# A change to a kernel

A Trainium2 kernel in raw Bass. Each change is traced through the code before it is run; then its result is given, and at the end why.

## The inputs

From the reference program:

~~~python
kernel_name = 'mk_adaln_d2_jaxref_r4_48ee40'
~~~

The reference program's inputs, by name, type and shape:

~~~text
L0_attn_x: float32 [4, 1024, 256]
L0_attn_w_qkv: float32 [768, 256]
L0_attn_w_conv1: float32 [256]
L0_ffn_Wr: float32 [48, 256]
L0_ffn_W1: float32 [48, 4, 256, 256]
L0_ffn_b1: float32 [48, 4, 256]
L0_ffn_W2: float32 [48, 4, 256, 64]
L0_ffn_b2: float32 [48, 4, 64]
L0_c: float32 [4, 256]
L0_wmod: float32 [256, 1536]
L1_attn_Wq: float32 [256, 16, 64]
L1_attn_Wk: float32 [256, 16, 64]
L1_attn_Wv: float32 [256, 16, 64]
L1_attn_Wo: float32 [16, 64, 256]
L1_attn_proj: float32 [64, 64]
L1_attn_W1: float32 [256, 1024]
L1_attn_b1: float32 [1024]
L1_attn_W2: float32 [1024, 256]
L1_attn_b2: float32 [256]
L1_attn_ln1_g: float32 [256]
L1_attn_ln1_b: float32 [256]
L1_attn_ln2_g: float32 [256]
L1_attn_ln2_b: float32 [256]
L1_ffn_W1: float32 [256, 1024]
L1_ffn_b1: float32 [1024]
L1_ffn_quantum_phases: float32 [1024]
L1_ffn_quantum_weights_real: float32 [1024]
L1_ffn_quantum_weights_imag: float32 [1024]
L1_ffn_W2: float32 [1024, 256]
L1_ffn_b2: float32 [256]
L1_c: float32 [4, 256]
L1_wmod: float32 [256, 1536]
~~~

## The kernel

This version passes the check below. Parts that the changes do not touch are left out, as marked.

~~~python
from contextlib import ExitStack
import concourse.bass as bass
from concourse import mybir
ALU = mybir.AluOpType
ACT = mybir.ActivationFunctionType
AX = mybir.AxisListType
F32 = mybir.dt.float32
F32R = mybir.dt.float32r
I32 = mybir.dt.int32
U32 = mybir.dt.uint32
P = 128
B, N, D = 4, 1024, 256
T = B * N
NT = T // P
TB = N // P
KD = D // P
G = 4
GT = G * P
NG = NT // G
E, S, M = 48, 4, 256
KS = D // S
CAP = int(1.5 * T / E)
H, DH, MF = 16, 64, 64
HD = H * DH
CH = HD // P
# ... lines 26 to 30 left out
DN = float(DH) ** -0.25
# ... lines 32 to 37 left out
    def __init__(self, eng, sem, base=0):
        self.eng, self.sem, self.base, self.n = eng, sem, base, 0
    def start(self, base):
        self.base, self.n = base, 0
    def mark(self, ins):
        self.n += 1
        ins.then_inc(self.sem, 1)
    def sync(self):
        self.eng.wait_ge(self.sem, self.base + self.n)
# ... lines 47 to 54 left out
    def sb(self, name, shape, dt=F32):
        return self.ctx.enter_context(self.nc.sbuf_tensor(name, shape, dt))
    def ps(self, name, shape, dt=F32):
        return self.ctx.enter_context(self.nc.psum_tensor(name, shape, dt))
    def sem(self, name):
        handle = self.nc.alloc_semaphore(name=name)
        self.signals.append(handle)
        return handle
# ... lines 63 to 77 left out
SHIFT_A, GAIN_A, SHIFT_B, GAIN_B = range(4)
FIRST_TILES, SECOND_TILES, FRONT_UPDATES = 2 * TB, 3 * TB // 2, 2 * G
def front(nc, mk, g, a):
    with ExitStack() as ctx:
# ... lines 82 to 84 left out
        wmod, rows = t.sb("wmod", [P, 2, KD, 6 * D]), t.sb("rows", [B, 2, 6, D])
# ... lines 86 to 93 left out
        pT, probe, sums = t.sb("pT", [P, KD]), t.sb("probe", [P, KD, 2 * B]), t.sb("probe_sums", [P, 2 * B])
        dot, moved, coef, pair = t.sb("dot", [P, NT]), t.sb("moved", [P, NT]), t.sb("coef", [P, NT]), t.sb("pair", [P, 2, NT])
        totals, offset, mixT = t.sb("totals", [P, 2 * B]), t.sb("mix_offset", [P, KD, B]), t.sb("mixT", [P, KD, B])
        keys, small, attnT = t.sb("keys", [B, D]), t.sb("small", [B, 4]), t.sb("attnT", [P, KD, B])
        peak, peak_row, peak_diag, inv = t.sb("peak", [P, B]), t.sb("peak_row", [B, 1]), t.sb("peak_diag", [B, B]), t.sb("inv_sum", [P, B])
# ... lines 99 to 129 left out
        peak_ready, peak_turned, diag_ready, peaks_done, shifted, score_exp = (
# ... lines 131 to 137 left out
        with nc.Block() as block:
# ... lines 139 to 194 left out
            def _(pool):
# ... lines 196 to 208 left out
                for b in range(B):
                    tiles = slice(b * TB, (b + 1) * TB)
# ... lines 211 to 229 left out
            def _(dve):
                v = Steps(dve, own)
                def statistics(b):
                    tiles = slice(b * TB, (b + 1) * TB)
# ... lines 234 to 514 left out
TOP = 8
PHASES = 3
EP = E // PHASES
LISTS = P // EP
AHEAD, STARTS, ROUND_SLOTS, COUNTS_AT = 8, (0, 0, 12), (0, 4, 8), (0, 8, 24)
HALF = P // 2
# ... lines 521 to 529 left out
def expert_choice(nc, mk, g, a):
    with ExitStack() as ctx:
# ... lines 532 to 540 left out
        sums = g.expert_sums
# ... lines 542 to 553 left out
        with ExitStack() as c3:
# ... lines 555 to 557 left out
            hT = t.sb("hT", [P, 2, KD, GT])
# ... lines 559 to 563 left out
            z_ready, turned, hT_ready, back_done, h_ready = (mk.sem("ec_z"), mk.sem("ec_turned"), mk.sem("ec_hT"), mk.sem("ec_back"),
# ... lines 565 to 567 left out
            h_out = [mk.sem("ec_h_out0"), mk.sem("ec_h_out1")]
            with nc.Block() as block:
# ... lines 570 to 625 left out
                def _(act):
# ... lines 627 to 634 left out
                    def modulate(n):
# ... lines 636 to 638 left out
                        for k in range(KD):
                            last = act.activation(hT[:, n % 2, k, :], tp[:, n % 2, k, :], ACT.Identity,
                                                  scale=g.modT[:, GAIN_B, k, n // 2:n // 2 + 1], bias=g.modT[:, SHIFT_B, k, n // 2:n // 2 + 1])
# ... lines 642 to 702 left out
        with ExitStack() as c2:
            t = Maker(nc, c2)
            XG, LEAD = 8, 5
            slot = t.sb("slot", [P, XG, 1], U32)
# ... lines 707 to 716 left out
            picks, topT, order, kept = t.sb("picks", [P, 2, HALF]), t.sb("topT", [P, HALF]), t.sb("order", [HALF, 2, P]), t.sb("kept", [HALF, P])
# ... lines 718 to 724 left out
            total, by_total, inv = t.sb("list_total", [P, 1]), t.sb("by_total", [P, EP]), t.sb("inv_total", [P, EP])
            w_turned = t.sb("w_turned", [P, CH, D])
            features = t.sb("features", [P, P])
# ... lines 728 to 735 left out
            added = [mk.sem("added_even"), mk.sem("added_odd")]
# ... lines 737 to 748 left out
            edge_ready, top_exp, counted, ranked, shifted, gathered, indexed, valued, weighed = (
                mk.sem("edge_ready"), mk.sem("top_exp"), mk.sem("top_counted"), mk.sem("top_ranked"), mk.sem("list_shifted"),
                mk.sem("list_gathered"), mk.sem("top_indexed"), mk.sem("list_valued"), mk.sem("list_weighed"))
            with nc.Block(no_gpsimd_drain=True) as block:
# ... lines 753 to 899 left out
                def _(dve):
                    v = Steps(dve, own)
                    def rounds(p, first, count):
                        for n in range(first, first + count):
                            cols = slice(n * TOP, (n + 1) * TOP)
# ... lines 905 to 1047 left out
                    dve.sem_inc(shifted, 1)
# ... lines 1049 to 1051 left out
                    dve.sem_inc(valued, 1)
                    rounds(1, 0, AHEAD)
                    weights(0)
                    def key_low(i, k):
                        dve.wait_ge(key_w_high, i + 1)
                        dve.tensor_tensor(g.key_w[i][1][:, k], g.key_raw[i][:, k], g.key_w[i][0][:, k].bitcast(F32), ALU.subtract).then_inc(key_w_low, 1)
                    for e in range(E):
# ... lines 1059 to 1064 left out
                        for p in range(1, PHASES):
# ... lines 1066 to 1083 left out
                            if e == COUNTS_AT[p] + 2:
                                move(moved, 3, 4)
                                dve.sem_inc(shifted, 1)
# ... lines 1087 to 1090 left out
                            if e == COUNTS_AT[p] + 4:
                                move(moved_w, 4, 3)
                                dve.sem_inc(valued, 1)
# ... lines 1094 to 1105 left out
                def _(pe):
# ... lines 1107 to 1129 left out
                    def join_indices(p):
                        pe.wait_ge(shifted, p + 1)
                        pe.matmul(pick_ps[:, 1, 0:EP], moved[:, 1, :], by_expert[:], start=True, stop=True).then_inc(gathered, 1)
                    def join_weights(p):
                        pe.wait_ge(valued, p + 1)
                        pe.matmul(pick_ps[:, 0, 16:16 + EP], moved_w[:, 1, :], by_expert[:], start=True, stop=True)
                        pe.matmul(pick_ps[:, 0, 32:32 + EP], g.ones[:], by_total[:], start=True, stop=True).then_inc(weighed, 1)
                    def turn(e):
                        pe.wait_ge(xg_in[e % XG], 16 * (e // XG + 1))
                        for k in range(KD):
                            last = pe.transpose(x_ps[:, e % 2, k * P:(k + 1) * P], xg[:, e % XG, k::KD], g.ident[:])
                        last.then_inc(turned, 1)
# ... lines 1142 to 1196 left out
                    pe.matmul(fold_ps[:, 512:512 + D], g.ones[:], w2_part[:], start=True, stop=True).then_inc(elu_consts, 1)
# ... lines 1198 to 1242 left out
                        back(e)
        mk.clear_signals()
KV_RING = 3
# ... lines 1246 to 1251 stand in the diff
TURN_STEP = G - 2
def split_products(pe, out, x, w, cols, start, stop):
    pe.matmul(out, x[0], w[0][:, cols], start=start, stop=False)
    pe.matmul(out, x[0], w[1][:, cols], start=False, stop=False)
    return pe.matmul(out, x[1], w[0][:, cols], start=False, stop=stop)
def project_tile(pe, out, hT, w, j):
    for half in range(2):
        cols = slice(half * 512, (half + 1) * 512)
        for k in range(KD):
            x = [part[:, k, j * P:(j + 1) * P] for part in hT]
            last = split_products(pe, out[:, cols], x, [part[:, k, :] for part in w], cols, k == 0, k == KD - 1)
    return last
def key_ring_order():
    order = []
# ... lines 1266 to 1278 stand in the diff
    with ExitStack() as ctx:
        t = Maker(nc, ctx)
# ... lines 1281 to 1287 stand in the diff
        st, mv, var, rstd = t.sb("k_st", [P, G, 6]), t.sb("k_mv", [P, G, 2]), t.sb("k_var", [P, G]), t.sb("k_rstd", [P, G])
        acc, ring = t.ps("k_acc", [P, KD, HD]), t.ps("k_ring", [P, 2, HD])
        slot = lambda u: ring[:, u % 2, :]
        landing = lambda n: hT[0][:, n % 2].bitcast(F32).rearrange("p k (i d) -> p (k i) d", i=2)
        first_landing = f.wide[:, 1, 0, :].rearrange("p (j d) -> p j d", j=G)
        first_turn = acc[:].rearrange("p k (i n) -> p (k i) n", i=2)[:, :, 0:D].rearrange("p j (k n) -> p j k n", k=KD)
        first_sum = t.sb("k_first_sum", [P, G, KD])
        next_raw = [dash[:, NG % 2, KD * i:KD * (i + 1), :] for i in range(2)]
        w_high, w_low = mk.sem("kw_high"), mk.sem("kw_low")
        tile_in = [mk.sem(f"k_tile_in{j}") for j in range(G)]
        tile_var, tile_rstd, tile_h, tile_turned, tile_high, tile_low = (mk.sem("k_tile_var"), mk.sem("k_tile_rstd"), mk.sem("k_tile_h"),
                                                                         mk.sem("k_tile_turned"), mk.sem("k_tile_high"), mk.sem("k_tile_low"))
        summed = mk.sem("k_group_summed")
        first_in, second_in = [mk.sem(f"sum0_in{i}") for i in range(KV_RING)], [mk.sem(f"sum1_in{i}") for i in range(2)]
        var_ready, rstd_ready, h_ready, h_out = mk.sem("k_var_ready"), mk.sem("k_rstd_ready"), mk.sem("k_h_ready"), [mk.sem(f"k_h_out{i}") for i in range(KV_RING)]
        turned, turn_high, turn_low = mk.sem("k_turned"), mk.sem("k_turn_high"), mk.sem("k_turn_low")
# ... lines 1304 to 1312 stand in the diff
        peak_line = lambda n: slot(use["peak", n])[0:1, 0:P]
        peak_column = lambda n: slot(use["peak", n])[:, P:P + 1]
        freed = {"turn": turn_low, "key": squared, "dash": shifted, "total": total_used, "peak": peak_all}
        with nc.Block() as block:
            @block.sync
            def _(sp):
                def load(n):
# ... lines 1320 to 1326 stand in the diff
                        sp.wait_ge(dash_done, (n - 1) * G)
                    sp.dma_start(landing(n), rows(g.expert_sums[1])).then_inc(second_in[n % 2], 16)
                for j in range(G):
                    sp.dma_start(hk[:, 0, j, :], g.expert_sums[0][j * P:(j + 1) * P, :]).then_inc(tile_in[j], 16)
                load(1)
                for n in range(NG):
                    if 2 <= n + 1 < NG:
                        load(n + 1)
                    if n:
                        sp.wait_ge(h_ready, n)
# ... lines 1337 to 1346 stand in the diff
                for i in range(KV_RING):
                    sp.wait_ge(h_out[i], 16 * len(range(i, NG, KV_RING)))
            @block.gpsimd
            def _(pool):
# ... lines 1351 to 1353 left out
                def group_sums(n):
                    h, x = hk[:, n], g.x[:, n * G:(n + 1) * G, :]
# ... lines 1356 to 1360 left out
                    pool.wait_ge(summed, 2)
                    pool.tensor_tensor(x, x, h, ALU.add).then_inc(summed, 1)
# ... lines 1363 to 1379 stand in the diff
                power(1)
# ... lines 1381 to 1387 stand in the diff
                def both_sums(n):
                    h = hk[:, n % KV_RING]
                    b = n // 2
                    dve.wait_ge(first_in[n % KV_RING], 16 * len(range(n % KV_RING or KV_RING, n + 1, KV_RING)))
# ... lines 1392 to 1394 left out
                def join(n):
                    rows = g.x[:, n * G:(n + 1) * G, :]
                    v(dve.tensor_tensor(rows, rows, hk[:, n % KV_RING], ALU.add))
# ... lines 1398 to 1408 left out
                def tile_rows(j):
# ... lines 1410 to 1412 left out
                    dve.scalar_tensor_tensor(h, h, rstd[:, j:j + 1], mod[:, 0, SA, :], ALU.mult, ALU.add).then_inc(tile_h, 1)
                def tile_turned_low(j):
                    dve.wait_ge(tile_high, j + 1)
                    high, low = (part[:, 0, :, j * P:(j + 1) * P] for part in hT)
                    dve.tensor_tensor(low, first_turn[:, j], high.bitcast(F32), ALU.subtract).then_inc(tile_low, 1)
                def rows(n):
# ... lines 1419 to 1425 left out
                    dve.tensor_tensor(h, h, mod[:, b:b + 1, SA, :].to_broadcast([P, G, D]), ALU.add).then_inc(h_ready, 1)
                def turned_low(n):
                    dve.wait_ge(turn_high, n)
                    part = [x[:, n % 2] for x in hT]
                    dve.tensor_tensor(part[1], slot(use["turn", n]).rearrange("p (k n) -> p k n", k=KD), part[0].bitcast(F32),
                                      ALU.subtract).then_inc(turn_low, 1)
                def weights_low(i, source):
                    dve.wait_ge(w_high, i - 1)
# ... lines 1434 to 1444 stand in the diff
                                      half_diag[:, j, :].unsqueeze(2).to_broadcast([P, H, MF]), ALU.subtract).then_inc(shifted, 1)
                def group_peak(n):
                    v.sync()
                    dve.reduce_max(tile_peak[:], row_peak[:], AX.X).then_inc(peak_part, 1)
                def peak_of_row(n):
                    dve.wait_ge(peak_turned, n + 1)
                    dve.reduce_max(peak_row[:], peak_line(n), AX.X).then_inc(peak_rowed, 1)
                def refer(n):
                    b = n // 2
                    so_far = f.peak[:, b:b + 1]
                    dve.wait_ge(peak_spread, n + 1)
                    v(dve.tensor_copy(g.pool_max[:], peak_column(n)))
# ... lines 1457 to 1463 stand in the diff
                        v(dve.tensor_copy(neg_peak[:], so_far))
                        v(dve.tensor_tensor(so_far, so_far, g.pool_max[:], ALU.max))
                        v(dve.tensor_tensor(ratio[:], neg_peak[:], so_far, ALU.subtract))
# ... lines 1467 to 1474 stand in the diff
                        out = f.sums[:, b, k, :]
                        if n % 2 == 0:
                            last = dve.tensor_copy(out, acc[:, k, :])
# ... lines 1478 to 1490 stand in the diff
                tile_rows(0)
                tile_statistics(1)
# ... lines 1493 to 1499 left out
                tile_statistics(3)
                diag(0)
# ... lines 1502 to 1525 stand in the diff
                                statistics(1)
                            elif n < 0 and j == 2:
                                rows(1)
                            elif n < 0:
                                pass
                            elif j == 0:
                                both_sums(n + 2)
                            elif j == 1:
                                join(n + 2)
                                statistics(n + 2)
# ... lines 1536 to 1545 stand in the diff
                    act.wait_ge(turned, n)
                    for k in range(KD):
                        out, rows = hT[0][:, n % 2, k, :], slot(use["turn", n])[:, k * GT:(k + 1) * GT]
                        if n < NG:
                            last = act.activation(out, rows, ACT.Copy, accum_out=f.h_sum[:, n, k:k + 1])
                        else:
                            last = act.activation(out, rows, ACT.Copy)
# ... lines 1553 to 1561 stand in the diff
                        if n % 2:
                            act.activation(ratio[:], ratio[:], ACT.Exp)
# ... lines 1564 to 1569 stand in the diff
                        last = act.activation(hT[0][:, 0, k, j * P:(j + 1) * P], first_turn[:, j, k], ACT.Copy, accum_out=first_sum[:, j, k:k + 1])
                    last.then_inc(tile_high, 1)
                for j in range(G):
                    act.dma_start(first_landing[:, j, :], g.expert_sums[1][j * P:(j + 1) * P, :]).then_inc(tile_in[j], 16)
                tile_turned_high(0)
                for n in range(-1, NG):
                    for j in range(G):
                        if n + 1 < NG:
                            square((n + 1) * G + j)
                        if n < 0 and j + 1 < G:
                            tile_turned_high(j + 1)
                        if n >= 0 and j < 2:
# ... lines 1582 to 1587 stand in the diff
                    act.activation(w[i][0][:], next_raw[i], ACT.Copy).then_inc(w_high, 1)
                turned_high(NG)
            @block.tensor
            def _(pe):
                def take(u):
                    if u >= 2:
                        kind, i = order[u - 2]
                        pe.wait_ge(freed[kind], i if kind == "turn" else i + 1)
                def tile_turn(j):
                    pe.wait_ge(tile_h, j + 1)
                    for k in range(KD):
                        last = pe.transpose(first_turn[:, j, k], hk[:, 0, j, k * P:(k + 1) * P], g.ident[:])
                    last.then_inc(tile_turned, 1)
                def turn(n):
                    u = use["turn", n]
                    if n < NG:
                        pe.wait_ge(h_ready, n)
                    else:
                        pe.wait_ge(rows_in, 16)
                    take(u)
                    for k in range(KD):
                        for j in range(G):
                            last = pe.transpose(slot(u)[:, k * GT + j * P:k * GT + (j + 1) * P], hk[:, n % KV_RING, j, k * P:(k + 1) * P],
                                                g.ident[:])
                    last.then_inc(turned, 1)
                def project(kind, i, done):
                    n, u = i // G, use[kind, i]
                    if n == 0:
                        pe.wait_ge(tile_low, i + 1)
                    elif i % G == 0:
# ... lines 1618 to 1643 stand in the diff
                    take(use["peak", n])
                    pe.matmul(peak_line(n), tile_peak[:], g.ident[:], start=True, stop=True).then_inc(peak_turned, 1)
                def spread_peak(n):
                    pe.wait_ge(peak_rowed, n + 1)
                    pe.matmul(peak_column(n), g.ones[0:1, :], peak_row[:], start=True, stop=True).then_inc(peak_spread, 1)
# ... lines 1649 to 1677 stand in the diff
def query_ring_order():
    order = []
    for s in range(-Q_AHEAD, NT):
        i = s + Q_AHEAD
        if i < NT:
            order += [("query", i), ("dash", i)]
            if i % G == TURN_STEP and i + G < NT:
                order.append(("turn", i // G + 1))
# ... lines 1686 to 1691 left out
def performer_queries(nc, mk, g, a, f):
    use, order = query_ring_order()
    with ExitStack() as ctx:
# ... lines 1695 to 1697 left out
        hT, w = f.hT, f.w
        e, prod, squares = f.wide[:, 0, 0:3, :], f.wide[:, 0, 3, :], f.wide[:, 1, 3, :]
        qnT = f.wide[:, 1, 0:2, :].rearrange("p i (c n) -> p i c n", c=CH)
        kv = f.wide[:, 1, 2, :].rearrange("p (c n) -> p c n", c=CH)
        half_diag, top, move = t.sb("q_half_diag", [P, 2, H]), t.sb("q_top", [P, H]), t.sb("q_shift", [P, H])
        total, inv = t.sb("q_total", [P, H]), t.sb("q_inv", [P, H])
# ... lines 1704 to 1706 left out
        slot = lambda u: ring[:, u % 2, :]
# ... lines 1708 to 1711 left out
        query_done, squared, dash_done, shifted, exp_done = (mk.sem("query_done"), mk.sem("query_squared"), mk.sem("q_dash_done"),
# ... lines 1713 to 1723 left out
        rows_turned, rows_high, rows_low, net_high, net_low = (mk.sem("q_rows_turned"), mk.sem("q_rows_high"), mk.sem("q_rows_low"),
# ... lines 1725 to 1727 left out
        with nc.Block() as block:
# ... lines 1729 to 1769 left out
            def _(dve):
                v = Steps(dve, own)
                def turned_low(n):
                    part = [x[:, n % 2] for x in hT]
                    dve.wait_ge(turn_high, n)
                    dve.tensor_tensor(part[1], slot(use["turn", n]).rearrange("p (k n) -> p k n", k=KD), part[0].bitcast(F32),
                                      ALU.subtract).then_inc(turn_low, 1)
# ... lines 1777 to 1781 left out
                def diag(i):
                    dve.wait_ge(squared, i + 1)
                    v.mark(dve.tensor_reduce(half_diag[:, i % 2, :], by_head(squares), AX.X, ALU.add))
                def shift(i):
                    ps = by_head(slot(use["dash", i]))
                    dve.wait_ge(dash_done, i + 1)
# ... lines 1788 to 1791 left out
                    dve.tensor_tensor(by_head(e[:, i % 3, :]), ps, move[:].unsqueeze(2).to_broadcast([P, H, MF]),
                                      ALU.subtract).then_inc(shifted, 1)
                def normalise(i):
                    row = e[:, i % 3, :]
                    dve.wait_ge(exp_done, i + 1)
# ... lines 1797 to 1817 left out
                def net_weights_low(k):
                    dve.wait_ge(net_high, k + 1)
                    dve.tensor_tensor(nf.w1[1][:, k], nf.raw[:, k], nf.w1[0][:, k].bitcast(F32), ALU.subtract).then_inc(net_low, 1)
                def net_turned_low():
                    for k in range(KD):
                        dve.wait_ge(rows_high, k + 1)
                        dve.scalar_tensor_tensor(nf.rowsT[1][:, k], slot(use["rows", 0])[:, k * GT:(k + 1) * GT], g.ln1_col[:, 0, k:k + 1],
                                                 nf.rowsT[0][:, k].bitcast(F32), ALU.mult, ALU.subtract).then_inc(rows_low, 1)
# ... lines 1826 to 1828 left out
                dve.sem_inc(alpha_in, 1)
# ... lines 1830 to 1860 left out
            def _(act):
                def turned_high(n):
                    act.wait_ge(turned, n)
                    act.activation(hT[0][:, n % 2], slot(use["turn", n]).rearrange("p (k n) -> p k n", k=KD), ACT.Copy).then_inc(turn_high, 1)
                def square(i):
                    act.wait_ge(query_done, i + 1)
                    if i:
                        act.wait_ge(shifted, i)
                    act.activation(squares, slot(use["query", i]), ACT.Square, scale=0.5 ** 0.5 * DN).then_inc(squared, 1)
                def exp(i):
                    act.wait_ge(shifted, i + 1)
                    act.activation(e[:, i % 3, :], e[:, i % 3, :], ACT.Exp).then_inc(exp_done, 1)
                def cross(i):
# ... lines 1874 to 1876 left out
                    act.activation(qnT[:, i % 2], turn_ps[:], ACT.Copy).then_inc(crossed_out, 1)
                def spread(b):
                    shaped = slot(use["kv", b]).rearrange("p (c n) -> p c n", c=CH)
# ... lines 1880 to 1897 left out
                def net_turned_high():
                    act.wait_ge(rows_turned, 1)
                    for k in range(KD):
                        act.activation(nf.rowsT[0][:, k], slot(use["rows", 0])[:, k * GT:(k + 1) * GT], ACT.Copy,
                                       scale=g.ln1_col[:, 0, k:k + 1]).then_inc(rows_high, 1)
# ... lines 1903 to 1929 left out
            def _(pe):
# ... lines 1931 to 1934 left out
                def turn(n):
                    u = use["turn", n]
                    pe.wait_ge(h_in[n % HQ], 16 * (n // HQ + 1))
                    take(u)
                    for k in range(KD):
                        for j in range(G):
                            last = pe.transpose(slot(u)[:, k * GT + j * P:k * GT + (j + 1) * P], hq[:, n % HQ, j, k * P:(k + 1) * P],
                                                g.ident[:])
                    last.then_inc(turned, 1)
# ... lines 1944 to 2015 left out
        self.rows, self.rowsT, self.raw, self.w1 = rows, rowsT, raw, w1
# ... lines 2017 to 2021 left out
    rows = at("ff_rows", [P, 2, G, D], SUMS_AT, F32)
# ... lines 2023 to 2034 left out
        f.sums = t.sb("kv_sums", [P, B, KD, HD])
        t.sb("w_parts", [P, 4 * KD * HD])
        f.w = g.key_w
        f.hT = (t.sb("hT_hi", [P, 2, KD, GT], F32R), t.sb("hT_lo", [P, 2, KD, GT], F32R))
        f.wide = t.sb("wide_rows", [P, 2, G, HD])
        f.peak, f.h_sum = t.sb("key_peak", [P, B]), t.sb("key_h_sum", [P, NG, KD])
# ... lines 2041 to 2053 left out
def ring_order():
    order = []
# ... lines 2056 to 2061 left out
def networks(nc, mk, keep, g, a, f, out):
    use = ring_order()
# ... lines 2064 to 2067 left out
    with ExitStack() as ctx:
# ... lines 2069 to 2074 left out
        rows, raw = nf.rows, nf.raw
# ... lines 2076 to 2088 left out
        part, b1, offset, angle = wave_tables(g)
# ... lines 2090 to 2093 left out
        slot = lambda u: ring[:, u % RINGS, :]
# ... lines 2095 to 2102 left out
        full, turn_high, ring_free, exp_done = mk.sem("ff_full"), mk.sem("ff_turn_high"), mk.sem("ff_ring_free"), mk.sem("ff_exp_done")
# ... lines 2104 to 2110 left out
        with nc.Block() as block:
# ... lines 2112 to 2135 left out
            def _(act):
# ... lines 2137 to 2155 left out
                def turned_high(n):
                    for i in range(KD):
                        scale = ln1_col[:, 0, i:i + 1] if is_elu(n) else gain_col[:, i, batch(n):batch(n) + 1]
# ... lines 2159 to 2253 left out
            def _(dve):
# ... lines 2255 to 2267 left out
                def turned_low(n):
                    for i in range(KD):
                        scale = ln1_col[:, 0, i:i + 1] if is_elu(n) else gain_col[:, i, batch(n):batch(n) + 1]
                        dve.wait_ge(turn_high, (n - 1) * KD + i + 1)
                        dve.scalar_tensor_tensor(rowsT[1][n % 2][:, i, :], slot(turn_use(n, i)), scale,
                                                 rowsT[0][n % 2][:, i, :].bitcast(F32), ALU.mult, ALU.subtract).then_inc(ring_free, 1)
                def weights_low(i):
                    dve.wait_ge(high_done, i)
                    dve.tensor_tensor(w1[i][1][:], raw[:], w1[i][0][:].bitcast(F32), ALU.subtract).then_inc(low_done, 1)
# ... lines 2277 to 2411 left out
            def _(pe):
# ... lines 2413 to 2415 left out
                def turn(n):
                    if n >= 2:
                        pe.wait_ge(rows_ready, n - 1)
                    for i in range(KD):
                        u = turn_use(n, i)
                        take(u)
                        for j in range(G):
                            last = pe.transpose(slot(u)[:, j * P:(j + 1) * P], rows[:, n % 2, j, i * P:(i + 1) * P], g.ident[:])
                        last.then_inc(full, 1)
                def up(n, c):
# ... lines 2426 to 2430 left out
                    for d in range(KD):
                        cols = slice(c * P, (c + 1) * P)
# ... lines 2433 to 2466 left out
def program(nc, a, out):
    with ExitStack() as ctx:
        mk = Maker(nc, ctx)
# ... lines 2470 to 2473 left out
        g.ident, g.flip, g.ones = mk.sb("ident", [P, P]), mk.sb("flip", [P, P]), mk.sb("ones", [P, P])
# ... lines 2475 to 2484 left out
        g.expert_sums = [nc.dram_tensor(f"expert_sum{i}_dram", (T, D), F32, kind="Internal").ap() for i in range(2)]
# ... lines 2486 to 2514 left out
~~~

## The check

Each version is built for the chip and then run in the instruction-level simulator with its race detector on. The run must end, and the outputs must be finite and agree with the reference within bounds. A version can fail by a data race, a semaphore race, a deadlock, NaN or inf, wrong values, a read of memory that it has not written, or a refusal by the build. The simulator fills memory that was never written with NaN and refuses most reads of bytes that still belong to an earlier tile.

## Change 1, to the kernel above

~~~diff
--- before.py
+++ after.py
@@ -1246,6 +1246,7 @@
 HQ = 3
 SLAB = KD * HD * 4
 SUMS_AT, WV_AT = 77056, 212704
+HK_AT, WIDE_AT = 200032, 158976
 ROWS_AT_STEP, WEIGHTS_AT_STEP = NT - 5, NT - 5
 TURN_AT_STEP = NT - 2
 Q_AHEAD = 2
@@ -1266,13 +1267,16 @@
     for n in range(-1, NG):
         for j in range(G):
             if n + 1 < NG:
-                order += [("key", (n + 1) * G + j), ("dash", (n + 1) * G + j)]
-        if n + 2 < NG or n + 1 == NG:
-            order.append(("turn", min(n + 2, NG)))
-        if n >= 0:
-            order.append(("total", n))
-        if n + 1 < NG:
-            order.append(("peak", n + 1))
+                order.append(("key", (n + 1) * G + j))
+            if n >= 0 and j == 0:
+                order.append(("peak", n))
+                if n:
+                    order.append(("total", n - 1))
+            if j == G - 1 and n + 2 < NG:
+                order.append(("turn", n + 2))
+            if n + 1 < NG:
+                order.append(("dash", (n + 1) * G + j))
+    order += [("turn", NG), ("total", NG - 1)]
     return {use: u for u, use in enumerate(order)}, order
 def performer_keys(nc, mk, g, a, f):
     use, order = key_ring_order()
@@ -1281,7 +1285,14 @@
         mod = g.modb[:].rearrange("p b (s d) -> p b s d", s=6)
         hk = t.sb("hk", [P, KV_RING, G, D])
         hT, w, dash = f.hT, f.w, f.wide
-        squares = t.sb("k_squares", [P, 2, HD])
+        squares = t.sb("k_squares", [P, HD])
+        hk_high = t.sb("hk_hi", [P, 2, G, D], F32R)
+        hk_low = nc.alloc_sbuf_tensor_at("hk_lo", [P, KV_RING, G, D], F32R, offset=HK_AT)
+        e_low = nc.alloc_sbuf_tensor_at("features_lo", [P, 2, G, HD], F32R, offset=WIDE_AT)
+        early_high = nc.alloc_sbuf_tensor_at("features_hi", [P, 2, HD], F32R, offset=SUMS_AT + 3 * SLAB)
+        def e_high(i):
+            n = i // G
+            return early_high[:, i % 2, :] if n < NG - 2 else hT[i % 2][:, n % 2].rearrange("p k n -> p (k n)")
         k_all = t.sb("k_all", [P, HD])
         half_diag, row_peak, tile_peak = t.sb("k_half_diag", [P, G, H]), t.sb("k_row_peak", [P, G]), t.sb("k_tile_peak", [P, 1])
         neg_peak, ratio = t.sb("k_neg_peak", [P, 1]), t.sb("k_ratio", [P, 1])
@@ -1304,9 +1315,11 @@
         key_done, squared, dash_done, shifted = mk.sem("key_done"), mk.sem("key_squared"), mk.sem("k_dash_done"), mk.sem("k_shifted")
         peak_part, peak_all, neg_ready, exp_done = (mk.sem("k_peak_part"), mk.sem("k_peak_all"),
                                                              mk.sem("k_neg_ready"), mk.sem("k_exp"))
-        added, all_ready, sums_done, total_done, sums_used, total_used = (
-            mk.sem("k_added"), mk.sem("k_all_ready"), mk.sem("k_sums_done"), mk.sem("k_total_done"), mk.sem("k_sums_used"),
+        added, all_ready, tile_summed, total_done, sums_used, total_used = (
+            mk.sem("k_added"), mk.sem("k_all_ready"), mk.sem("k_tile_summed"), mk.sem("k_total_done"), mk.sem("k_sums_used"),
             mk.sem("k_total_used"))
+        e_high_done, e_low_done, hk_high_done, hk_low_done, diag_done = (mk.sem("k_e_high"), mk.sem("k_e_low"), mk.sem("k_hk_high"),
+                                                                         mk.sem("k_hk_low"), mk.sem("k_diag_done"))
         own, next_in, rows_in = mk.sem("k_dve"), mk.sem("qw_in"), mk.sem("q_rows_in")
         peak_turned, peak_rowed, peak_spread = mk.sem("k_peak_turned"), mk.sem("k_peak_rowed"), mk.sem("k_peak_spread")
         peak_row = t.sb("k_peak_row", [1, 1])
@@ -1320,7 +1333,7 @@
                     def rows(part):
                         return part[n * GT:(n + 1) * GT, :].rearrange("(t p) d -> p t d", p=P)
                     if n >= KV_RING:
-                        sp.wait_ge(sums_done, n - KV_RING + 1)
+                        sp.wait_ge(tile_summed, (n - KV_RING + 1) * G)
                         sp.wait_ge(h_out[n % KV_RING], 16 * (n // KV_RING))
                     sp.dma_start(hk[:, n % KV_RING], rows(g.expert_sums[0])).then_inc(first_in[n % KV_RING], 16)
                     if n >= 2:
@@ -1337,10 +1350,10 @@
                     else:
                         sp.wait_ge(tile_h, G)
                     sp.dma_start(f.h_dram[n * GT:(n + 1) * GT, :].rearrange("(t p) d -> p t d", p=P), hk[:, n % KV_RING]).then_inc(h_out[n % KV_RING], 16)
-                sp.wait_ge(sums_done, NG - KV_RING + 1)
+                sp.wait_ge(tile_summed, (NG - KV_RING + 1) * G)
                 sp.wait_ge(h_out[NG % KV_RING], 16 * (NG // KV_RING))
                 sp.dma_start(hk[:, NG % KV_RING], f.h_dram[0:GT, :].rearrange("(t p) d -> p t d", p=P)).then_inc(rows_in, 16)
-                sp.wait_ge(sums_done, NG - 1)
+                sp.wait_ge(tile_summed, (NG - 1) * G)
                 sp.wait_ge(all_ready, NG - 1)
                 sp.dma_start(next_raw[0], a["L1_attn_Wq"].rearrange("(k p) h d -> p k (h d)", p=P)).then_inc(next_in, 16)
                 sp.dma_start(next_raw[1], f.folded[1].rearrange("(k p) n -> p k n", p=P)).then_inc(next_in, 16)
@@ -1363,17 +1376,19 @@
                 def tile_power(j):
                     pool.wait_ge(tile_var, j + 1)
                     rsqrt_rows(pool, rstd[:, j:j + 1], var[:, j:j + 1], g.minus_half, 1, tile_rstd)
-                def add_features(n):
-                    e = dash[:, n % 2]
+                def add_first(n):
                     pool.wait_ge(exp_done, n * G + 2)
                     if n:
                         pool.wait_ge(total_done, n)
-                    pool.tensor_tensor(k_all[:], e[:, 0, :], e[:, 1, :], ALU.add).then_inc(added, 1)
-                    tiles = G if n < NG - 1 else G - 1
-                    for j in range(2, tiles):
-                        pool.wait_ge(added, n * (G - 2) + j - 1)
-                        pool.wait_ge(exp_done, n * G + j + 1)
-                        pool.tensor_tensor(k_all[:], k_all[:], e[:, j, :], ALU.add).then_inc(added if j < tiles - 1 else all_ready, 1)
+                    pool.tensor_tensor(k_all[:], dash[:, n % 2, 0, :], dash[:, n % 2, 1, :], ALU.add).then_inc(added, 1)
+                def add_feature(n, j):
+                    pool.wait_ge(added, n * (G - 2) + j - 1)
+                    pool.wait_ge(exp_done, n * G + j + 1)
+                    pool.tensor_tensor(k_all[:], k_all[:], dash[:, n % 2, j, :], ALU.add).then_inc(added if j < G - 1 else all_ready, 1)
+                def feature_low(n, j):
+                    pool.wait_ge(e_high_done, n * G + j + 1)
+                    pool.tensor_tensor(e_low[:, n % 2, j, :], dash[:, n % 2, j, :], e_high(n * G + j).bitcast(F32),
+                                       ALU.subtract).then_inc(e_low_done, 1)
                 for j in range(G):
                     tile_power(j)
                 group_sums(1)
@@ -1381,7 +1396,14 @@
                 for n in range(NG):
                     if n + 2 < NG:
                         power(n + 2)
-                    add_features(n)
+                    add_first(n)
+                    if n < NG - 1:
+                        feature_low(n, 0)
+                        feature_low(n, 1)
+                    for j in range(2, G):
+                        add_feature(n, j)
+                        if n < NG - 1:
+                            feature_low(n, j)
             @block.vector
             def _(dve):
                 v = Steps(dve, own)
@@ -1434,11 +1456,15 @@
                     dve.tensor_tensor(w[i % 2][1][:], source[i % 2], w[i % 2][0][:].bitcast(F32), ALU.subtract).then_inc(w_low, 1)
                 def diag(i):
                     dve.wait_ge(squared, i + 1)
-                    v.mark(dve.tensor_reduce(half_diag[:, i % G, :], squares[:, i % 2, :].rearrange("p (h m) -> p h m", h=H), AX.X, ALU.add))
+                    v.mark(dve.tensor_reduce(half_diag[:, i % G, :], squares[:].rearrange("p (h m) -> p h m", h=H), AX.X, ALU.add))
+                    v.sync()
+                    dve.sem_inc(diag_done, 1)
                 def shift(i):
                     n, j = i // G, i % G
                     ps = slot(use["dash", i])
                     dve.wait_ge(dash_done, i + 1)
+                    if n >= 2:
+                        dve.wait_ge(tile_summed, i - 2 * G + 1)
                     v.sync()
                     v.mark(dve.reduce_max(row_peak[:, j:j + 1], ps, AX.X))
                     dve.tensor_tensor(dash[:, n % 2, j, :].rearrange("p (h m) -> p h m", h=H), ps.rearrange("p (h m) -> p h m", h=H),
@@ -1457,7 +1483,9 @@
                     dve.sem_inc(peak_all, 1)
                     if n:
                         dve.wait_ge(exp_done, n * G)
-                        dve.wait_ge(total_used, n)
+                    if n >= 2:
+                        dve.wait_ge(total_used, n - 1)
+                        dve.wait_ge(sums_used, KD * (n - 1))
                     if n % 2 == 0:
                         v(dve.tensor_copy(so_far, g.pool_max[:]))
                     else:
@@ -1467,8 +1495,7 @@
                     dve.tensor_scalar(neg_peak[:], so_far, -1.0, None, ALU.mult).then_inc(neg_ready, 1)
                 def add_sums(n):
                     b = n // 2
-                    total = slot(use["total", n])
-                    dve.wait_ge(sums_done, n + 1)
+                    dve.wait_ge(tile_summed, (n + 1) * G)
                     if n % 2:
                         dve.wait_ge(sums_used, KD * n)
                     for k in range(KD):
@@ -1478,13 +1505,28 @@
                         else:
                             last = dve.scalar_tensor_tensor(out, out, ratio[:], acc[:, k, :], ALU.mult, ALU.add)
                         last.then_inc(sums_used, 1)
+                def add_total(n):
+                    b = n // 2
+                    shaped = slot(use["total", n]).rearrange("p (i d) -> p i d", i=B)
                     dve.wait_ge(total_done, n + 1)
-                    shaped = total.rearrange("p (i d) -> p i d", i=B)
                     if n % 2 == 0:
                         dve.tensor_copy(f.ksum(b), shaped).then_inc(total_used, 1)
                     else:
                         dve.wait_ge(total_used, n)
                         dve.scalar_tensor_tensor(f.ksum(b), f.ksum(b), ratio[:], shaped, ALU.mult, ALU.add).then_inc(total_used, 1)
+                def rows_low(n):
+                    dve.wait_ge(hk_high_done, n + 1)
+                    dve.wait_ge(h_out[n % KV_RING], 16 * (n // KV_RING + 1))
+                    dve.tensor_tensor(hk_low[:, n % KV_RING], hk[:, n % KV_RING], hk_high[:, n % 2].bitcast(F32), ALU.subtract).then_inc(hk_low_done, 1)
+                def last_feature_low(j):
+                    n = NG - 1
+                    if j < G - 1:
+                        dve.wait_ge(added, n * (G - 2) + max(j, 1))
+                    else:
+                        dve.wait_ge(all_ready, NG)
+                    dve.wait_ge(e_high_done, n * G + j + 1)
+                    dve.tensor_tensor(e_low[:, n % 2, j, :], dash[:, n % 2, j, :], e_high(n * G + j).bitcast(F32),
+                                      ALU.subtract).then_inc(e_low_done, 1)
                 tile_sums(0)
                 tile_statistics(0)
                 tile_sums(1)
@@ -1502,24 +1544,26 @@
                 shift(0)
                 tile_rows(3)
                 tile_turned_low(2)
-                for n in range(-1, NG):
-                    if n >= 1:
-                        add_sums(n - 1)
-                    if n >= 0:
-                        refer(n)
-                    if n + 1 == NG:
-                        for i in range(2, 4):
-                            weights_low(i, next_raw)
-                        turned_low(NG)
-                        continue
+                for n in range(-1, NG - 1):
                     for j in range(G):
                         i = (n + 1) * G + j
                         if i:
                             diag(i)
+                        if j == 0 and n >= 0:
+                            refer(n)
+                            if n:
+                                add_total(n - 1)
+                        if j == G - 1 and n + 2 < NG:
+                            turned_low(n + 2)
+                        if i:
                             shift(i)
                         if i == 1:
                             tile_turned_low(3)
                             v.mark(dve.tensor_reduce(f.h_sum[:, 0, :], first_sum[:].rearrange("p j k -> p k j"), AX.X, ALU.add))
+                        if j == 0 and n >= 0:
+                            rows_low(n)
+                        if j == 1 and n >= 1:
+                            add_sums(n - 1)
                         if n + 2 < NG:
                             if n < 0 and j == 1:
                                 dve.wait_ge(summed, 3)
@@ -1536,10 +1580,18 @@
                             elif j == 2:
                                 rows(n + 2)
                     group_peak(n + 1)
-                    if n + 2 < NG:
-                        turned_low(n + 2)
                     peak_of_row(n + 1)
+                refer(NG - 1)
+                add_total(NG - 2)
+                rows_low(NG - 1)
+                add_sums(NG - 2)
+                for j in range(G):
+                    last_feature_low(j)
+                for i in range(2, 4):
+                    weights_low(i, next_raw)
+                turned_low(NG)
                 add_sums(NG - 1)
+                add_total(NG - 1)
             @block.scalar
             def _(act):
                 def turned_high(n):
@@ -1553,9 +1605,9 @@
                     last.then_inc(turn_high, 1)
                 def square(i):
                     act.wait_ge(key_done, i + 1)
-                    if i >= 2:
-                        act.wait_ge(shifted, i - 1)
-                    act.activation(squares[:, i % 2, :], slot(use["key", i]), ACT.Square, scale=0.5 ** 0.5 * DN).then_inc(squared, 1)
+                    if i:
+                        act.wait_ge(diag_done, i)
+                    act.activation(squares[:], slot(use["key", i]), ACT.Square, scale=0.5 ** 0.5 * DN).then_inc(squared, 1)
                 def exps(n, first, last):
                     if first == 0:
                         act.wait_ge(neg_ready, n + 1)
@@ -1564,6 +1616,22 @@
                     for j in range(first, last):
                         e = dash[:, n % 2, j, :]
                         act.activation(e, e, ACT.Exp, bias=neg_peak[:]).then_inc(exp_done, 1)
+                def feature_high(n, j):
+                    i = n * G + j
+                    act.wait_ge(exp_done, i + 1)
+                    if i >= 2:
+                        act.wait_ge(tile_summed, i - 1)
+                    if n >= NG - 2 and j == 0:
+                        act.wait_ge(dash_done, (n + 1) * G)
+                    act.activation(e_high(i), dash[:, n % 2, j, :], ACT.Copy).then_inc(e_high_done, 1)
+                def rows_high(n):
+                    if n:
+                        act.wait_ge(h_ready, n)
+                    else:
+                        act.wait_ge(tile_h, G)
+                    if n >= 2:
+                        act.wait_ge(tile_summed, (n - 1) * G)
+                    act.activation(hk_high[:, n % 2], hk[:, n % KV_RING], ACT.Copy).then_inc(hk_high_done, 1)
                 def tile_turned_high(j):
                     act.wait_ge(tile_turned, j + 1)
                     for k in range(KD):
@@ -1582,6 +1650,10 @@
                             exps(n, 2 * j, 2 * j + 2)
                         if j == G - 1 and n + 2 < NG:
                             turned_high(n + 2)
+                        if n >= 0:
+                            feature_high(n, j)
+                        if j == G - 1 and n + 1 < NG:
+                            rows_high(n + 1)
                 act.wait_ge(next_in, 32)
                 act.wait_ge(dash_done, NT)
                 for i in range(2):
@@ -1618,26 +1690,28 @@
                         pe.wait_ge(turn_low, n)
                     take(u)
                     project_tile(pe, slot(u), [x[:, n % 2] for x in hT], w[0 if kind == "key" else 1], i % G).then_inc(done, 1)
-                def sums(n, j, k):
+                def sums(i, k):
+                    n, j = i // G, i % G
                     if k == 0:
-                        pe.wait_ge(exp_done, n * G + j + 1)
-                    if j == 0 and n:
-                        pe.wait_ge(sums_used, KD * (n - 1) + k + 1)
+                        pe.wait_ge(e_low_done, i + 1)
+                    if j == 0:
+                        pe.wait_ge(hk_low_done, n + 1)
+                        if n:
+                            pe.wait_ge(sums_used, KD * (n - 1) + k + 1)
+                    rows = [hk_high[:, n % 2, j, k * P:(k + 1) * P], hk_low[:, n % KV_RING, j, k * P:(k + 1) * P]]
+                    features = [e_high(i), e_low[:, n % 2, j, :]]
                     for half in range(2):
                         cols = slice(half * 512, (half + 1) * 512)
-                        last = pe.matmul(acc[:, k, cols], hk[:, n % KV_RING, j, k * P:(k + 1) * P], dash[:, n % 2, j, cols],
-                                         start=(j == 0), stop=(j == G - 1))
-                    if j == G - 1 and k == KD - 1:
-                        last.then_inc(sums_done, 1)
+                        last = split_products(pe, acc[:, k, cols], rows, features, cols, j == 0, j == G - 1)
+                    if k == KD - 1:
+                        last.then_inc(tile_summed, 1)
                 def total(n):
                     u = use["total", n]
                     pe.wait_ge(all_ready, n + 1)
                     take(u)
                     for half in range(2):
                         cols = slice(half * 512, (half + 1) * 512)
-                        last = pe.matmul(slot(u)[:, cols], g.ones[:], k_all[:, cols], start=True, stop=(n < NG - 1))
-                        if n == NG - 1:
-                            last = pe.matmul(slot(u)[:, cols], g.ones[:], dash[:, n % 2, G - 1, cols], start=False, stop=True)
+                        last = pe.matmul(slot(u)[:, cols], g.ones[:], k_all[:, cols], start=True, stop=True)
                     last.then_inc(total_done, 1)
                 def peak_turn(n):
                     pe.wait_ge(peak_part, n + 1)
@@ -1649,29 +1723,30 @@
                 tile_turn(0)
                 for n in range(-1, NG):
                     for j in range(G):
-                        i = (n + 1) * G + j
+                        i, late = (n + 1) * G + j, n * G + j - 2
                         if n + 1 < NG:
                             project("key", i, key_done)
+                        if n < 0 and j + 1 < G:
+                            tile_turn(j + 1)
+                        if n >= 0 and j == 0:
+                            peak_turn(n)
+                        if j == G - 1 and n + 2 < NG:
+                            turn(n + 2)
+                        if late >= 0:
+                            sums(late, 0)
                         if n >= 0 and j == 0:
                             spread_peak(n)
-                        if n < 0 and j + 1 < G:
-                            tile_turn(j + 1)
-                        if n >= 0 and j:
-                            sums(n, j - 1, 0)
+                            if n:
+                                total(n - 1)
                         if n + 1 < NG:
                             project("dash", i, dash_done)
-                        if n >= 0 and j:
-                            sums(n, j - 1, 1)
-                    if n + 2 < NG:
-                        turn(n + 2)
-                    elif n + 1 == NG:
-                        turn(NG)
-                    if n >= 0:
-                        for k in range(KD):
-                            sums(n, G - 1, k)
-                        total(n)
-                    if n + 1 < NG:
-                        peak_turn(n + 1)
+                        if late >= 0:
+                            sums(late, 1)
+                turn(NG)
+                for i in range(NT - 2, NT):
+                    for k in range(KD):
+                        sums(i, k)
+                total(NG - 1)
         mk.clear_signals()
 def kv_step(b):
     return -1 if b == 0 else TB * b - 3
~~~

### Trace

1. The diff, in order.
- Constants `HK_AT`, `WIDE_AT` are added.
- `key_ring_order` is reordered: peak and total move to j=0, turn goes between key and dash.
- `squares` is halved. `hk_high` is a new 8192 B tile. `hk_low`, `e_low` and `early_high` go at fixed addresses, and `e_high(i)` selects `early_high` or `hT`.
- `sums_done` becomes the per-tile `tile_summed`. There are five new semaphores.
- SP waits are rescaled by G.
- Pool: `add_first`, `add_feature`, `feature_low`.
- DVE: `diag_done`, a new wait in `shift`, changed waits in `refer`, a split `add_total`, `rows_low`, `last_feature_low`, and a new loop and tail.
- ACT: `square` waits on `diag_done`; `feature_high` and `rows_high` are added.
- PE: three-product `sums`, two tiles late; `total` is simplified.

2. Do the fixed addresses hit what they should? From SUMS_AT 77056: `f.sums` is 32768 B, to 109824; w_parts 32768 to 142592; the two hT tiles 16384 to 158976, which is `WIDE_AT`; wide 32768 to 191744; peak 32 and h_sum 64 to 191840. `HK_AT` 200032 is 8192 further, in left-out lines. An independent check: the query tiles after the same point take 12288 for hq plus 128+64+64+64+64 = 384, giving 212704 = `WV_AT`. So hk starts at 200032, and `hk_low` and `e_low` lie exactly on hk and dash with the same shapes. Both subtractions are in place. `early_high` is at 101632..109824, the slab of `f.sums` for b=3.

3. Space: hk ends at 212320. Adding hk_high 8192, squares 4096 and k_all 4096 gives 228704. half_diag 256 gives 228960. row_peak, tile_peak, neg_peak and ratio, 32 each, give 229088. k_st 96, k_mv 32, var 32, rstd 32, first_sum 32 and peak_row 32 give 229344. The Trainium skill's SBUF page gives 224 KiB = 229376 physical; the sum ends 32 bytes below that. Its 16 KiB scratch is not at the top here, since the passing WV tile already reaches 220896. Fits, narrowly.

4. Ring order against PE. For n>=1, j=0 PE issues key, `peak_turn`, `spread_peak`, `total(n-1)`, dash; j=3 issues key, turn, dash. The list has key, peak, total, dash and key, turn, dash. At n=-1, j=3 it is key3, turn1, dash3 on both sides. The tail is key31, dash31, peak7, total6, turn8, total7; PE matches.

5. In-place rows: who still reads hk[n%3] when `rows_low(n)` writes? ACT `rows_high` is closed by `hk_high_done`. The store is closed by `dve.wait_ge(h_out[n % KV_RING], 16 * (n // KV_RING + 1))`; store n+3 cannot start before h_ready n+3, later on DVE, so the count is unambiguous. PE turn(n) finished before `turned_low(n)`. The next load waits `tile_summed` (n-KV_RING+1)*G; for n=3 that is 4, the four tiles of group 0. For `hk_high[:, n % 2]`, `rows_high(2)` waits 4, group 0 summed.

6. In-place features: `feature_low(n, j)` follows `add_first` or `add_feature(n, j)` on Pool and itself reads the very bytes that it overwrites, and `e_high_done` means ACT has read the tile. Group 7 is on DVE: added reaches 15 after `add_first(7)`, 16 after j=2, and all_ready 8 after j=3. The waits are 15, 15, 16 and 8. `shift(8)` rewrites dash slot 0 tile 0 after `tile_summed` 1. These all match.

7. Can Pool's and DVE's increments of `e_low_done` mix? DVE runs `add_sums(6)` first, waiting `tile_summed` 28; sums(27) needed `e_low_done` 28. Pool's 28 are all in before DVE adds the 29th.

8. `e_high`: `feature_high(i)` waits `tile_summed` i-1, so sums(i-2), the last use of that parity, has completed, and `feature_low(i-2)` before it. From group 6 the home is hT[:, 0]; j=0 waits dash_done 28, so its projections are over. Group 7 uses hT[:, 1] after dash_done 32. `turned_high(8)` overwrites hT[0][:, 0] only after next_in 32, whose DMAs followed `tile_summed` 28. `turned_low(8)` follows turn_high. Slab b=3 is first written by `add_sums(6)`, after group 5's sums. Landing DMAs end with load(7), before hT[:, 1] is reused.

9. Does the startup cycle? `square(2)` now needs diag_done 2. DVE runs diag(1) before `tile_turned_low(3)`, which needs ACT's tile_high 4 issued after square(2). No cycle. `turned_low(1)` at j=3 needs h_ready 1 from `rows(1)` at j=2, and turn1's slot needs shifted 3, already done. Advances.

10. Middle trip, n=1. DVE at j=0 runs diag(8), refer(1), add_total(0), shift(8), rows_low(1), then `both_sums(3)`, which needs load(3), hence `tile_summed` 4, hence sums(3) at PE (1,1). Could PE be stuck behind DVE? key 9 needs total 0 used: add_total(0) came earlier. dash 9 needs dash 8 shifted: done. sums(3) needs e_low_done 4; Pool iteration 0 needs only `power(2)`, supplied at DVE (0,1), and ACT at (0,3). ACT's `feature_high(0,3)` waits sums(1), issued at PE (0,3). refer(1) needs spread_peak(1), after sums(2,0), which needs e_low_done 3. Clear.

11. `sums(4)` starts at PE (1,2): hk_low_done 2 from DVE (1,0), sums_used 1 and 2 from `add_sums(0)` at DVE (1,1), itself needing sums(3). This also keeps DVE and PE apart on the acc banks. `first_turn` shares acc, and sums(0) waits hk_low_done 1, after DVE's `tile_turned_low(3)`. ratio: refer(3) waits total_used 2 and sums_used 4, so both users of group 1's ratio are done.

12. Tail. rows_low(7) waits h_out[1] 48: stores 1, 4, 7. last_feature_low(0) lets sums(28) run; feature_high(7,2) needs 29, feature_high(7,3) needs 30, from sums(29) at PE (7,3). ACT then converts the weights; DVE has issued all four lows before `weights_low`. turn(8) waits rows_in (tile_summed 24, h_out[2] 32) and peak_all 8, all earlier. sums(30), sums(31) and total(7) follow; total's take is total_used 7. Nothing waits backwards.

13. Operands and arithmetic: stationary is [128,128] F32R, moving is 512 wide F32R within one bank, with start only on tile 0's first product and stop only on tile 3's last. high*high + high*low + low*high drops only low*low. `total` now covers all four tiles in k_all, and group 7's fourth is added by Pool. Pool touches no PSUM.

14. Weighing: no fault was found. The tightest points are the SBUF space, whose sum ends 32 bytes below the physical size, and the left-out 8192 B before hk, which `WV_AT` confirms. The riskiest access is `rows_low` overwriting hk while its store may be reading, closed by the `h_out` wait. A pass is forecast.

Verdict before the run: it passes the check (chance of passing: 83 in 100).

### Result

The version passed the check. It also gave the right result on a Trainium2 chip.

## Why change 1 passed

A near version failed with a data race:

~~~text
RaceCondition: Single-core race (core 0)
READ(wide_rows) without proper synchronization with prior op WRITE(wide_rows) which is Activation instruction #603, but this READ is only synchronized with Activation instructions through #602.
Prior Instruction I-7032 : ACT Activation wait:S[k_neg_ready]>=1 out=[dt.float32@wide_rows_set:[[8192, 128], [1, 1024]]] in=[dt.float32@wide_rows_set:[[8192, 128], [1, 1024]], dt.float32@k_neg_peak_set:[[1, 128], [1, 1]], 1, 0] func=ActivationFunctionType.Exp  update:S[k_exp]++1
[cut]
~~~

From that version to this one:

~~~diff
--- before.py
+++ after.py
@@ -1619,4 +1619,5 @@
                 def feature_high(n, j):
                     i = n * G + j
+                    act.wait_ge(exp_done, i + 1)
                     if i >= 2:
                         act.wait_ge(tile_summed, i - 1)
~~~

The easiest place to break is inside ACT. `exps` rewrites `dash` in place, and `feature_high` then reads the same bytes on the same engine. The passing version holds the read with `act.wait_ge(exp_done, i + 1)`, which counts the completed exponentials of tiles 0 to i.

The near version lacks only that line. Its message names a write of `wide_rows` by I-7032, an Exp waiting on `k_neg_ready` >= 1, and a read synchronized only through Activation #602, one short of #603. The message shown does not name the reader. It is likely `feature_high(0, 0)`: tiles 0 and 1 have no `tile_summed` wait, and for later tiles, j=3 apart, `tile_summed` at i-1 covers the sums up to tile i-2, not the exponential of tile i.

The deciding rule is that, off TensorE, program order on one engine does not make a compute instruction's written result visible to the next instruction. The message enforces it. The Trainium skill's VectorE page reports stale same-engine reads, including a ScalarE accumulator output used as the next `scale`. Its ScalarE page says back-to-back ACTIVATEs overlap by about 93 ns. Neither page measures this exact full-tile pair, and no chip run of the near version is shown. The passing version gave the right result there.

The trace in hindsight. The forecast was right, but its reasons miss the closest risk. Step 8 follows `feature_high` through `tile_summed` and `dash_done` and passes over `act.wait_ge(exp_done, i + 1)`. Step 14 names `rows_low` as the riskiest access instead.

The recounted values agree: 229344 of 229376 bytes, `added` at 15 and 16, `e_low_done` 28, `h_out` 48.

Steps 2 and 3 rest partly on left-out lines: the 8192 B before `hk`, the size of `hq`, and the tile at `WV_AT`. The pass settles that the kernel fits and that the ring order ends.

To carry over. When a change adds an ACT instruction that reads what an earlier ACT instruction wrote in SBUF, find a wait that covers that write for the same tile (its own completion count is the plainest), or an explicit drain or a draining barrier between the two. A wait on another engine's progress with an older tile does not cover it when no wait behind that progress covers the write.
